# A change to a kernel

A Trainium2 kernel in raw Bass. Each change is traced through the code before it is run; then its result is given, and at the end why.

## The kernel

This version passes the check below. Parts that the changes do not touch are left out, as marked.

~~~python
from contextlib import ExitStack
import concourse.bass as bass
from concourse import mybir
F32 = mybir.dt.float32
BF16 = mybir.dt.bfloat16
I32 = mybir.dt.int32
ALU = mybir.AluOpType
ACT = mybir.ActivationFunctionType
X = mybir.AxisListType.X
P = 128
BIG = 1.0e30
NODE_BITS = 13
# ... lines 13 to 19 left out
        self.heads, self.rank, _ = q.shape
        self.hidden = w1.shape[1]
        self.experts0 = wd.shape[0]
        self.experts1, _, self.hidden1 = w1x.shape
        self.edges = edge_index.shape[1]
        self.nodes = self.rows * self.steps
        self.cols = self.nodes // P
        self.tiles = self.steps // P
        self.per_part = self.edges // P
        self.group_t = 64
# ... lines 30 to 33 left out
class Core:
    def __init__(self, nc, ctx):
        self.nc, self.ctx = nc, ctx
        self.sems = {}
    def sb(self, name, shape, dt=F32, ctx=None):
        return (ctx or self.ctx).enter_context(self.nc.sbuf_tensor(name, shape, dt))
    def ps(self, name, shape, ctx):
        return ctx.enter_context(self.nc.psum_tensor(name, shape, F32))
    def sem(self, name):
        assert name not in self.sems
        self.sems[name] = self.ctx.enter_context(self.nc.semaphore(name))
        return self.sems[name]
    def dram(self, name, shape, dt=F32):
        return self.nc.dram_tensor(name, shape, dt, kind="Internal").ap()
    def clear(self, sems, gathers=()):
        with self.nc.Block() as block:
            @block.sync
            def _(sp):
                for s in sems:
                    sp.sem_clear(s)
            @block.gpsimd
            def _(pool):
                for s in gathers:
                    pool.dma_reset(range(s.num, s.num + 1))
                    pool.sem_clear(s)
# ... lines 59 to 61 left out
def load_weights(core, s, m, w):
    nc = core.nc
    H, R, D = s.heads, s.rank, s.dim
# ... lines 65 to 68 left out
    sb = core.sb
# ... lines 70 to 86 left out
    m.w1x = sb("w1x", [D, n1, s.hidden1])
    m.b1x = sb("b1x", [P, n1])
    m.w2x = sb("w2x", [P, n1, D])
    m.b2x = sb("b2x", [P, n1, D])
    m.first_slot = sb("first_slot", [P, 8])
    m.minus_half = sb("minus_half", [P, s.cols])
    m.iota_t = sb("iota_t", [P, 8], I32)
    m.part_sign = sb("part_sign", [P, 1])
    m.query = sb("query", [P, s.rows, s.query_cols], I32)
    m.tok = sb("tok", [P, s.cols], I32)
# ... lines 97 to 102 left out
    with ExitStack() as ctx:
# ... lines 104 to 107 left out
        tok_in = sb("tok_in", [s.cols, P], I32, ctx)
        tok_f = sb("tok_f", [s.cols, P], F32, ctx)
        pidx = sb("pidx", [P, 1], I32, ctx)
        turn_ps = core.ps("turn_ps", [P, 8, 512], ctx)
        with nc.Block() as block:
            @block.sync
            def _(sp):
# ... lines 115 to 121 left out
                for i, a in enumerate((w["L1_ffn_att_src"], w["L1_ffn_att_dst"])):
                    sp.dma_start(att[:, i, :, :].rearrange("p a b -> p (a b)"),
                                 a.rearrange("(o h) e -> o (h e)", o=1).to_broadcast([D, 16])).then_inc(raw_in, 16)
# ... lines 125 to 129 left out
                sp.dma_start(m.w1x[:], w["L1_ffn_W1"].rearrange("e d f -> d e f")).then_inc(weights_in, 16)
                sp.dma_start(m.w2x[:], w["L1_ffn_W2"].rearrange("e f d -> f e d")).then_inc(weights_in, 16)
                rows = ((m.bg[:], w["L0_ffn_bg"]), (m.bgat[:], w["L1_ffn_b_gat"]), (m.gamma[:], w["L1_ffn_ln_gamma"]),
                        (m.beta[:], w["L1_ffn_ln_beta"]))
                for to, a in rows:
                    sp.dma_start(to, a.rearrange("(o n) -> o n", o=1).to_broadcast([P, a.shape[0]])).then_inc(weights_in, 16)
                for to, a in ((m.bd, w["L0_ffn_bd"]), (m.b2x, w["L1_ffn_b2"])):
                    sp.dma_start(to[:].rearrange("p e d -> p (e d)"),
                                 a.rearrange("(o e) d -> o (e d)", o=1).to_broadcast([P, a.shape[0] * D])).then_inc(weights_in, 16)
                with nc.allow_non_contiguous_dma(reason="bias columns, a few hundred elements"):
                    sp.dma_start(m.b1[:], w["L0_ffn_b1"].rearrange("(c p) -> p c", p=P)).then_inc(weights_in, 16)
                    sp.dma_start(m.b1x[:], w["L1_ffn_b1"].rearrange("e p -> p e")).then_inc(weights_in, 16)
                sp.wait_ge(weights_in, 16 * (6 + hc + 4 + 2 + 2 - 1))
            @block.gpsimd
            def _(pool):
                pool.memset(m.ident[:], 0.0)
                pool.memset(m.minus_half[:], -0.5)
                pool.iota(m.iota_t[:], [[-1, 8]], base=8, channel_multiplier=0)
                pool.iota(pidx[:], [[0, 1]], base=0, channel_multiplier=1)
                pool.iota(m.query[:], [[P * s.query_cols, s.rows], [P, s.query_cols]], base=0, channel_multiplier=1)
                pool.drain()
                pool.affine_select(out=m.ident[:], in_=m.ident[:], compare_op=ALU.not_equal, fill=1.0, base=0,
                                   pattern=[[-1, P]], channel_multiplier=1).then_inc(ident_made, 1)
            @block.tensor
            def _(pe):
                pe.wait_ge(ident_made, 1)
                pe.wait_ge(toks_float, 1)
                pe.wait_ge(raw_in, 16 * (2 * groups + 7))
                n = 0
                for i in range(2):
                    for g in range(groups):
                        pe.transpose(turn_ps[0:D, n, 0:P], qraw[:, i, g, :], m.ident[:]).then_inc(turned, 1)
                        n += 1
                for i in range(3):
                    pe.transpose(turn_ps[0:D, n, 0:D], raw1[:, i, :], m.ident[0:D, 0:D]).then_inc(turned, 1)
                    n += 1
                pe.transpose(turn_ps[:, n, 0:s.cols], tok_f[:], m.ident[0:s.cols, 0:s.cols]).then_inc(turned, 1)
            @block.vector
            def _(v):
                v.wait_ge(raw_in, 16 * (2 * groups + 7))
                v.tensor_copy(tok_f[:], tok_in[:]).then_inc(toks_float, 1)
                v.tensor_tensor(prod[:], att[:], m.wnode[:, 0:16].rearrange("p (h e) -> p h e", h=4)[:, None, :, :].to_broadcast([D, 2, 4, 4]), ALU.mult)
# ... lines 172 to 188 left out
                v.tensor_copy(m.tok[:], turn_ps[:, n, 0:s.cols])
def embed_and_sort(core, s, m, w):
    nc = core.nc
    D = s.dim
    parts = 125
    per = s.vocab // parts
    smooth = core.dram("smooth", [s.vocab, D])
    m.keys = core.dram("keys", [s.edges // 32, 32], I32)
# ... lines 197 to 202 stand in the diff
    table_in = core.sem("table_in")
    pair_summed = core.sem("pair_summed")
# ... lines 205 to 217 left out
    with ExitStack() as ctx:
        halo = core.sb("halo", [parts, per + 4, D], F32, ctx)
        pair = core.sb("pair", [parts, per, D], F32, ctx)
        acc = core.sb("acc", [parts, per, D], F32, ctx)
        ends = core.sb("ends", [P, 2, F], I32, ctx)
# ... lines 223 to 228 stand in the diff
            @block.sync
            def _(sp):
# ... lines 231 to 233 left out
                sp.dma_start(halo[1:parts, 0:2, :], rows[0:parts - 1, per - 2:per, :]).then_inc(table_in, 16)
                sp.dma_start(halo[0:parts - 1, per + 2:per + 4, :], rows[1:parts, 0:2, :]).then_inc(table_in, 16)
# ... lines 236 to 241 stand in the diff
                sp.dma_start(m.keys.rearrange("(p b) f -> p (b f)", p=P), ibuf[0]).then_inc(keys_out, 16)
                sp.dma_start(m.keys_before[1:s.edges + 1].rearrange("(p f) -> p f", p=P), ibuf[0]).then_inc(keys_out, 16)
                sp.dma_start(m.keys_before[0:1].rearrange("(o n) -> o n", o=1), sentinel[:]).then_inc(keys_out, 16)
                sp.dma_start(m.pivots, first[:].bitcast(I32)).then_inc(keys_out, 16)
                with nc.allow_non_contiguous_dma(reason="one key a partition"):
                    sp.dma_start(m.pivot_row.rearrange("o p -> p o"), first[:, 0:1].bitcast(I32)).then_inc(pivot_in, 16)
                sp.wait_ge(pivot_in, 16)
# ... lines 249 to 254 stand in the diff
                pool.tensor_tensor(pair[:], halo[:, 1:per + 1, :], halo[:, 3:per + 3, :], ALU.add).then_inc(pair_summed, 1)
                pool.wait_ge(smooth_out, 16)
                for c in range(s.cols):
                    gather(pool, m.h[:, c, :], smooth, m.tok[:, c:c + 1]).then_inc(tokens_in, 16)
                pool.wait_ge(tokens_in, 16 * s.cols)
            @block.tensor
            def _(pe):
                cur = 1
                for t in range(TURNS):
                    pe.wait_ge(ready_to_turn, t + 1)
                    if t:
                        pe.wait_ge(half_copied, 2 * t)
                    src = m.turn_src[t]
                    for k in range(16):
                        last = pe.transpose(turn_ps[:, k // 4, (k % 4) * P:(k % 4 + 1) * P],
                                            buf[src][:, k * P:(k + 1) * P], m.ident[:])
                    last.then_inc(turn_made, 1)
            @block.scalar
            def _(act):
                for t in range(TURNS):
                    act.wait_ge(turn_made, t + 1)
                    act.copy(buf[1 - m.turn_src[t]][:, F // 2:F], turn_ps[:, 2:4, :].rearrange("p a b -> p (a b)")).then_inc(half_copied, 1)
# ... lines 277 to 282 stand in the diff
                v.tensor_scalar(ibuf[1], dst, s.nodes, NODE_BITS + 1, ALU.bitwise_and, ALU.logical_shift_left)
                v.drain()
# ... lines 285 to 311 left out
                def turn():
                    t = state["turn"]
                    v.nop().then_inc(ready_to_turn, 1)
# ... lines 315 to 319 left out
                free_bits = F.bit_length() - 1
# ... lines 321 to 349 left out
                v.nop().then_inc(sorted_, 1)
def turn_sources(s):
    free_bits, part_bits, cur, out = s.per_part.bit_length() - 1, 7, 0, []
# ... lines 353 to 361 left out
class Attention:
    def __init__(self, core, s, tag, heads, rank, mem, ps):
        self.s, self.heads, self.rank, self.mem, self.ps = s, heads, rank, mem, ps
        sem = core.sem
# ... lines 366 to 376 left out
    def tensor(self, pe, qb, kb, qT, kT, values):
        s, T = self.s, self.s.tiles
        K = self.rank + 1
        half = s.steps // 2
        n_max = [0]
        def max_tile(h, c):
            for u in range(2):
# ... lines 384 to 386 left out
                pe.matmul(self.ps.lo[:, n % 2, :], qb(h)[:, c * P:(c + 1) * P], kb(h)[:, u * half:(u + 1) * half],
                          start=True, stop=True).then_inc(self.max_scored, 1)
                n_max[0] += 1
        def shift_row(h):
            pe.wait_ge(self.shift_ready, h + 1)
            for c in range(T):
                last = pe.matmul(self.ps.lo[0:1, c // 4, (c % 4) * P:(c % 4 + 1) * P], self.mem.shift[:, h % 2, c:c + 1],
                                 self.mem.ident[:], start=True, stop=True)
            last.then_inc(self.shift_turned, 1)
        def score(h, c):
# ... lines 397 to 401 left out
            for u in range(2):
                last = pe.matmul(self.ps.mid[:, n % 2, u * half:(u + 1) * half], kT(h)[0:K, c * P:(c + 1) * P],
                                 qT(h)[0:K, u * half:(u + 1) * half], start=True, stop=True)
            last.then_inc(self.scored, 1)
        def weigh(h, c):
# ... lines 407 to 410 left out
            for i in range(T):
                last = pe.matmul(self.ps.hi[:, i // 4, (i % 4) * 65:(i % 4 + 1) * 65],
                                 self.mem.probs[:, n % 3, i * P:(i + 1) * P], values(h, c),
                                 start=(c == 0 and i % 4 == 0), stop=(c == T - 1), skip_group_check=True)
            last.then_inc(self.weighted, 1)
# ... lines 416 to 435 left out
    def vector(self, v, qT, residual, scale):
# ... lines 437 to 448 left out
        def add(h):
# ... lines 450 to 462 left out
            v.nop().then_inc(self.head_added, 1)
# ... lines 464 to 470 left out
def tower(core, s, m, w):
    nc = core.nc
    T, D, H, R = s.tiles, s.dim, s.heads, s.rank
    half = s.steps // 2
# ... lines 475 to 477 left out
    NE = s.experts0
    QC = s.query_cols
    m.x4T = core.sb("x4T", [D, s.nodes])
    m.node = core.sb("node", [P, s.cols, 24])
    m.starts = core.sb("starts", [P, s.rows, QC])
    sem = core.sem
# ... lines 484 to 489 left out
    with ExitStack() as ctx:
        sb = lambda name, shape, dt=F32: core.sb("tw_" + name, shape, dt, ctx)
# ... lines 492 to 504 left out
        HT = qT[:, 2:2 + hc, :]
# ... lines 506 to 522 left out
        ps = Store()
        ps.lo = core.ps("lo", [P, 2, 512], ctx)
        ps.mid = core.ps("mid", [P, 2, 1024], ctx)
        ps.hi = core.ps("hi", [P, 2, 512], ctx)
        a0 = Attention(core, s, "a0", H, R, mem, ps)
        a1 = Attention(core, s, "a1", 1, D, mem, ps)
        with nc.Block() as block:
            @block.vector
            def _(v):
                v.memset(kT[R:R + 1, :, :], 1.0)
                v.memset(k1T[D:D + 1, :], 1.0)
                v.memset(V[:, :, :, 64:65], 1.0)
        with nc.Fori(0, s.rows) as b:
            cols = bass.ts(b, T)
            with nc.Block() as block:
                @block.gpsimd
                def _(pool):
                    def inverse_root(n):
                        pool.wait_ge(q["lnd"], n)
                        pool.drain()
                        pool.tensor_scalar(stat[:, 2, :], stat[:, 1, :], 1.0 / D, 1e-5, ALU.mult, ALU.add)
                        pool.drain()
                        pool.tensor_tensor(stat[:, 3, :], stat[:, 2, :], m.minus_half[:, 0:T], ALU.pow).then_inc(q["powed"], 1)
                    inverse_root(1)
                    pool.wait_ge(q["piv_ready"], 1)
                    for j in range(QC):
                        gather(pool, piv2[:, j, :], m.pivots, row_i[:, j:j + 1]).then_inc(piv_in, 16)
                    pool.wait_ge(q["blk_ready"], 1)
                    for j in range(QC):
                        gather(pool, blk[:, j, :], m.keys, blk_i[:, j:j + 1]).then_inc(blk_in, 16)
                    pool.wait_ge(piv_in, 16 * QC)
                    pool.wait_ge(blk_in, 16 * QC)
                    for n in range(2, 5):
                        inverse_root(n)
                @block.tensor
                def _(pe):
                    def turn(n, slot, free):
# ... lines 560 to 562 left out
                        for c in range(T):
                            last = pe.transpose(ps.mid[0:D, slot, c * P:(c + 1) * P], xln[:, c, :], m.ident[:])
                        last.then_inc(q["turned"], 1)
                    def wide(out, left, right):
                        for u in range(2):
                            last = pe.matmul(out[:, u * half:(u + 1) * half], left, right[:, u * half:(u + 1) * half],
# ... lines 569 to 594 left out
                    for c in range(T):
                        for k in range(hc):
                            last = pe.matmul(ps.lo[:, 0, c * NE:(c + 1) * NE], HT[:, k, c * P:(c + 1) * P], m.wg[:, k, :],
                                             start=(k == 0), stop=(k == hc - 1))
                    last.then_inc(q["gate_scored"], 1)
                    for c in range(T):
                        if c >= 2:
                            pe.wait_ge(q["routed_taken"], c - 1)
                        for k in range(hc):
                            last = pe.matmul(ps.hi[:, c % 2, :], HT[:, k, c * P:(c + 1) * P],
                                             m.wd[:, k, :, :].rearrange("p e d -> p (e d)"), start=(k == 0), stop=(k == hc - 1))
                        last.then_inc(q["routed_scored"], 1)
# ... lines 607 to 610 left out
                    for c in range(T):
                        last = pe.matmul(ps.hi[:, 0, c * D:(c + 1) * D], xT[:, c * P:(c + 1) * P], m.wv1T[:], start=True, stop=True)
                    last.then_inc(q["v_scored"], 1)
# ... lines 614 to 619 left out
                    for c in range(T):
                        last = pe.matmul(ps.hi[:, 0, c * 24:(c + 1) * 24], xT[:, c * P:(c + 1) * P], m.wnode[:], start=True, stop=True)
                    last.then_inc(q["nodes_scored"], 1)
                @block.scalar
                def _(act):
                    def take_turn(n):
                        act.wait_ge(q["turned"], n)
                        act.copy(xT[:], ps.mid[0:D, 0, :]).then_inc(q["turn_taken"], 1)
                    take_turn(1)
                    for n in range(2 * groups):
# ... lines 630 to 633 left out
                        act.copy(staged[:, n % 2, :], ps.mid[:, n % 2, :]).then_inc(q["staged"], 1)
                        act.drain()
                        for j in range(per // 2):
                            last = act.copy(to[0:R, per * (n // 2) + j, :], staged[R * j:R * j + R, n % 2, :])
                        last.then_inc(q["a_took"], 1)
# ... lines 639 to 641 left out
                    for c in range(hc):
                        act.wait_ge(q["hidden_scored"], c + 1)
                        act.activation(HT[:, c, :], ps.mid[:, c % 2, :], ACT.Gelu, bias=m.b1[:, c:c + 1]).then_inc(q["hidden_taken"], 1)
# ... lines 645 to 647 left out
                    for n, to in enumerate((q1T, k1T)):
                        act.wait_ge(q["projected"], 2 * groups + n + 1)
                        act.copy(to[0:D, :], ps.mid[0:D, 1 - n, :]).then_inc(q["staged"], 1)
# ... lines 651 to 655 left out
                def _(v):
                    res = m.h[:, cols, :]
                    def norm(n):
# ... lines 659 to 662 left out
                        v.tensor_tensor(xln[:], res, stat[:, 0, :, None].to_broadcast([P, T, D]), ALU.subtract)
# ... lines 664 to 668 left out
                        v.nop().then_inc(q["lnd"], 1)
                        v.wait_ge(q["powed"], n)
                        v.tensor_tensor(xln[:], xln[:], stat[:, 3, :, None].to_broadcast([P, T, D]), ALU.mult).then_inc(q["normed"], 1)
                    query = m.query[:, bass.ts(b, 1), :].rearrange("p a b -> p (a b)")
                    v.tensor_tensor(cmp[:], m.pivot1[:].bitcast(F32)[:, None, :].to_broadcast([P, QC, P]),
                                    query.bitcast(F32)[:, :, None].to_broadcast([P, QC, P]), ALU.is_lt)
# ... lines 675 to 681 left out
                    for n in range(2 * groups):
# ... lines 683 to 685 left out
                        for j in range(per // 2, per):
                            last = v.tensor_copy(to[0:R, per * (n // 2) + j, :], staged[R * j:R * j + R, n % 2, :])
                        last.then_inc(q["v_took"], 1)
# ... lines 689 to 692 left out
                    v.tensor_tensor(cmp[:, :, 0:64], piv2[:].bitcast(F32), query.bitcast(F32)[:, :, None].to_broadcast([P, QC, 64]), ALU.is_lt)
# ... lines 694 to 703 left out
                    v.tensor_tensor(cmp[:, :, 0:32], blk[:].bitcast(F32), query.bitcast(F32)[:, :, None].to_broadcast([P, QC, 32]), ALU.is_lt)
# ... lines 705 to 707 left out
                    v.scalar_tensor_tensor(m.starts[:, bass.ts(b, 1), :].rearrange("p a b -> p (a b)"), where[:, 1, :], 32.0,
# ... lines 709 to 711 left out
                    v.tensor_tensor(logit[:], ps.lo[:, 0, 0:T * NE].rearrange("p (c e) -> p c e", e=NE),
                                    m.bg[:, None, :].to_broadcast([P, T, NE]), ALU.add)
# ... lines 714 to 716 left out
                    v.tensor_tensor(logit[:], logit[:], small[:, 0, :, None].to_broadcast([P, T, NE]), ALU.subtract)
                    v.drain()
                    v.nop().then_inc(q["logits_ready"], 1)
# ... lines 720 to 724 left out
                    v.tensor_tensor(logit[:], logit[:], small[:, 1, :, None].to_broadcast([P, T, NE]), ALU.mult)
# ... lines 726 to 728 left out
                    v.tensor_tensor(gate[:], logit[:], small[:, 2, :, None].to_broadcast([P, T, NE]), ALU.is_equal)
                    v.drain()
                    v.tensor_tensor(gate[:], gate[:], m.first_slot[:, None, 0:NE].to_broadcast([P, T, NE]), ALU.mult)
# ... lines 732 to 734 left out
                    v.tensor_tensor(gate[:], gate[:], small[:, 3, :, None].to_broadcast([P, T, NE]), ALU.is_equal)
# ... lines 736 to 738 left out
                    for c in range(T):
# ... lines 740 to 742 left out
                        v.tensor_tensor(mixed[:, c % 2, :, :], mixed[:, c % 2, :, :], gate[:, c, :, None].to_broadcast([P, NE, D]), ALU.mult)
# ... lines 744 to 749 left out
                    for n, (to, of) in enumerate(((qb, q1T), (kb, k1T))):
                        v.wait_ge(q["staged"], 2 * groups + n + 1)
                        v.tensor_copy(to[0:D, 0, :], of[0:D, :]).then_inc(q["v_took"], 1)
# ... lines 753 to 757 left out
                    v.tensor_copy(m.node[:, cols, :], ps.hi[:, 0, 0:T * 24].rearrange("p (c f) -> p c f", f=24))
            core.clear(list(q.values()) + a0.sems + a1.sems, (piv_in, blk_in))
def node_tables(core, s, m):
    nc = core.nc
    C = s.cols
# ... lines 763 to 776 stand in the diff
    starts_read = sem("starts_read")
    runs_turned = sem("runs_turned")
    place_ready = sem("place_ready")
    scattered = sem("scattered")
    NQ = s.rows * s.query_cols
# ... lines 782 to 788 stand in the diff
        place_i = sb("place_i", [P, C], I32)
        empty = sb("empty", [P, C])
        ps = core.ps("nt_ps", [P, 4, 512], ctx)
# ... lines 792 to 798 stand in the diff
                    v.memset(rows[:, :, 5 * h + 4:5 * h + 5], 1.0)
                v.tensor_copy(rows[:, :, 20:24], m.node[:, :, 16:20])
                v.drain()
                v.nop().then_inc(rows_built, 1)
# ... lines 803 to 806 left out
                v.tensor_copy(m.begin[:].rearrange("p i c -> p (i c)"), ps[:, 1, 0:2 * C])
                v.tensor_copy(m.after[:].rearrange("p i c -> p (i c)"), ps[:, 1, 2 * C:4 * C])
                v.drain()
                v.tensor_tensor(empty[:], m.begin[:, 0, :], m.after[:, 0, :], ALU.is_equal)
                v.drain()
# ... lines 812 to 817 stand in the diff
                pe.transpose(ps[:, 0, 0:P], flat[:, 0:P], m.ident[:])
                pe.transpose(ps[0:NQ - P, 0, P:2 * P], flat[:, P:NQ], m.ident[:]).then_inc(starts_turned, 1)
                pe.wait_ge(starts_read, 32)
                pe.transpose(ps[:, 1, 0:2 * C], line[:, 0, :], m.ident[:])
                pe.transpose(ps[:, 1, 2 * C:4 * C], line[:, 1, :], m.ident[:]).then_inc(runs_turned, 1)
# ... lines 823 to 831 stand in the diff
                sp.dma_start(start_line[0:P * P].rearrange("(c p) -> c p", p=P), startsT[:, 0, :]).then_inc(starts_written, 16)
                sp.dma_start(start_line[P * P:NQ * P].rearrange("(c p) -> c p", p=P), startsT[0:NQ - P, 1, :]).then_inc(starts_written, 16)
                sp.wait_ge(starts_written, 32)
                sp.dma_start(line[:, 0, :], start_line[0:2 * s.nodes].rearrange("(c p) -> c p", p=P)).then_inc(starts_read, 16)
                sp.dma_start(line[:, 1, :], start_line[1:2 * s.nodes + 1].rearrange("(c p) -> c p", p=P)).then_inc(starts_read, 16)
                sp.wait_ge(written, 32)
                sp.dma_start(m.last_row[:], m.table[s.nodes - 1:s.nodes, :].to_broadcast([P, 24])).then_inc(written, 16)
                sp.wait_ge(written, 48)
# ... lines 840 to 846 stand in the diff
                                            oob_is_err=False).then_inc(scattered, 16)
                pool.wait_ge(scattered, 16 * C)
def edges(core, s, m, w):
    nc = core.nc
# ... lines 851 to 857 stand in the diff
    m.expert = core.sb("expert", [P, s.cols, NX, D])
    sem = core.sem
# ... lines 860 to 863 left out
    gathered = sem("ed_gathered")
    row_dst_in = sem("ed_row_dst_in")
# ... lines 866 to 868 left out
    hid_scored = sem("ed_hid_scored")
# ... lines 870 to 876 stand in the diff
        before = sb("before", [P, TT], I32)
        src = sb("src", [P, TT], I32)
        run = sb("run", [P, 2, TT], I32)
        row_dst = sb("row_dst", [P, 1], I32)
# ... lines 881 to 896 left out
        acc = sb("acc", [P, 20, TT])
# ... lines 898 to 907 stand in the diff
                    sp.dma_start(key[:], m.keys.rearrange("(g p a) f -> g p (a f)", g=G, p=P)[bass.ts(g, 1)].rearrange("o p t -> (o p) t")).then_inc(keys_in, 16)
                    sp.dma_start(before[:], m.keys_before[0:s.edges].rearrange("(g p t) -> g p t", g=G, p=P)[bass.ts(g, 1)].rearrange("o p t -> (o p) t")).then_inc(keys_in, 16)
                    sp.dma_start(fill[:], m.dst_line.rearrange("(g p t) f -> g p t f", g=G, p=P)[bass.ts(g, 1)].rearrange("o p t f -> (o p) t f")).then_inc(fills_in, 16)
                    sp.wait_ge(row_built, 1)
                    sp.dma_start(m.results.rearrange("(g p t) f -> g p t f", g=G, p=P)[bass.ts(g, 1)].rearrange("o p t f -> (o p) t f"), rowout[:]).then_inc(stored, 16)
                    sp.wait_ge(stored, 16)
                @block.gpsimd
                def _(pool):
                    pool.wait_ge(src_ready, 1)
                    gather(pool, row_fill[:], m.dst_table, row_dst[:]).then_inc(row_dst_in, 16)
                    for t in range(TT):
# ... lines 919 to 943 stand in the diff
                                   arg[:, 1, :, None, :].to_broadcast([P, 4, 5, TT]), ACT.Exp).then_inc(exped, 1)
                @block.vector
                def _(v):
                    v.wait_ge(keys_in, 32)
                    v.tensor_scalar(src[:], key[:], s.nodes - 1, None, ALU.bitwise_and)
                    v.tensor_scalar(run[:, 0, :], key[:], NODE_BITS, None, ALU.logical_shift_right)
                    v.tensor_scalar(run[:, 1, :], before[:], NODE_BITS, None, ALU.logical_shift_right)
# ... lines 951 to 953 left out
                    v.nop().then_inc(src_ready, 1)
# ... lines 955 to 959 left out
                    v.tensor_scalar(m.row_open[:, bass.ts(g, 1)], one[:, 0:1], -BIG, None, ALU.mult)
# ... lines 961 to 964 left out
                    v.tensor_copy(carry4[:], carry[:, None, :].to_broadcast([P, 4, TT]))
# ... lines 966 to 968 left out
                    v.tensor_scalar(reset[:], carry4[:], BIG, -BIG, ALU.mult, ALU.add)
                    v.wait_ge(row_dst_in, 16)
                    v.scalar_tensor_tensor(fillT[:, :, 0], row_fill[:], one[:, 1:2], fillT[:, :, 0], ALU.mult, ALU.add)
# ... lines 972 to 980 stand in the diff
                    v.drain()
                    v.scalar_tensor_tensor(flat(e), flat(z), 0.2, flat(z), ALU.mult, ALU.max)
# ... lines 983 to 991 left out
                    v.nop().then_inc(logits_ready, 1)
                    v.wait_ge(exped, 1)
                    v.tensor_tensor(msg[:].rearrange("p (h f) t -> p h f t", f=5),
                                    got[:, :, 0:20].rearrange("p t (h f) -> p h f t", f=5),
                                    weight[:, :, None, :].to_broadcast([P, 4, 5, TT]), ALU.mult)
# ... lines 997 to 1001 left out
                    v.tensor_copy(m.row_sum[:, bass.ts(g, 1), :], acc[:, :, TT - 1:TT].rearrange("p f o -> p o f"))
                    v.tensor_copy(m.row_max[:, bass.ts(g, 1), :], mx[:, :, TT - 1:TT].rearrange("p f o -> p o f"))
# ... lines 1004 to 1010 stand in the diff
    rows = G * P
    carried = core.dram("carried", [rows + 1, 24])
    sem = core.sem
# ... lines 1014 to 1030 left out
    with ExitStack() as ctx:
        sb = lambda name, shape, dt=F32: core.sb("fi_" + name, shape, dt, ctx)
        value = [sb(f"value{i}", [P, C, 24]) for i in range(2)]
        place = sb("place", [P, 3, C])
        place_i = sb("place_i", [P, 3, C], I32)
        with ExitStack() as ctx2:
            sb2 = lambda name, shape, dt=F32: core.sb("fi_" + name, shape, dt, ctx2)
            pack = sb2("pack", [P, G, 96])
            sums = m.x4T[0:20, 0:rows]
            maxs = m.x4T[0:20, rows:2 * rows]
            decay = sb2("decay", [20, rows])
            chain = sb2("chain", [20, rows])
            carry = sb2("carry", [P, G, 24])
# ... lines 1044 to 1047 left out
            rounds = G // per_round
            with nc.Block() as block:
                @block.sync
                def _(sp):
                    sp.wait_ge(carry_built, 1)
                    sp.dma_start(carried[0:1, :], zero[:]).then_inc(carry_out, 16)
                    sp.dma_start(carried[1:rows + 1, :].rearrange("(g p) f -> p g f", p=P), carry[:]).then_inc(carry_out, 16)
                    sp.wait_ge(carry_out, 32)
                @block.gpsimd
                def _(pool):
                    pool.wait_ge(place_ready, 1)
                    for c in range(C):
                        gather(pool, value[0][:, c, :], m.results, place_i[:, 0, c:c + 1]).then_inc(runs_in, 16)
                    pool.wait_ge(carry_out, 32)
                    for c in range(C):
                        gather(pool, value[1][:, c, :], carried, place_i[:, 1, c:c + 1]).then_inc(carries_in, 16)
                    pool.wait_ge(runs_in, 16 * C)
                    pool.wait_ge(carries_in, 16 * C)
                @block.tensor
                def _(pe):
                    pe.wait_ge(packed, 1)
                    for r in range(rounds):
                        if r >= 2:
                            pe.wait_ge(v_taken, r - 1)
                            pe.wait_ge(a_taken, r - 1)
                        for i in range(per_round):
                            last = pe.transpose(ps[0:96, 2 * (r % 2) + i // 4, (i % 4) * P:(i % 4 + 1) * P],
                                                pack[:, r * per_round + i, :], m.ident[:])
                        last.then_inc(turned, 1)
                    pe.wait_ge(chained, 1)
                    for i, of in enumerate((sums, chain)):
                        for g in range(G):
                            last = pe.transpose(ps_back[:, 2 * i + g // 16, (g % 16) * 20:(g % 16 + 1) * 20],
                                                of[:, g * P:(g + 1) * P], m.ident[0:20, 0:20])
                    last.then_inc(turned_back, 1)
                @block.scalar
                def _(act):
                    for r in range(rounds):
                        act.wait_ge(turned, r + 1)
                        act.wait_ge(v_taken, r + 1)
                        span = slice(r * per_round * P, (r + 1) * per_round * P)
                        bank = ps[:, 2 * (r % 2):2 * (r % 2) + 2, :].rearrange("p a b -> p (a b)")
                        act.copy(sums[:, span], bank[0:20, :]).then_inc(a_taken, 1)
                    act.wait_ge(exp_wanted, 1)
                    act.activation(maxs, maxs, ACT.Exp)
                    act.activation(decay[:], decay[:], ACT.Exp).then_inc(exped, 1)
                @block.vector
                def _(v):
# ... lines 1096 to 1100 left out
                    v.tensor_copy(pack[:, :, 0:20], m.row_sum[:])
                    v.tensor_copy(pack[:, :, 32:52].rearrange("p g (h f) -> p g h f", f=5), m.row_max[:, :, :, None].to_broadcast([P, G, 4, 5]))
                    v.tensor_copy(pack[:, :, 64:84], m.row_open[:, :, None].to_broadcast([P, G, 20]))
                    v.drain()
                    v.nop().then_inc(packed, 1)
                    v.tensor_scalar(place_i[:, 1, :], place_i[:, 0, :], TT.bit_length() - 1, None, ALU.logical_shift_right)
                    v.drain()
                    v.tensor_scalar(place_i[:, 2, :], place_i[:, 1, :], TT.bit_length() - 1, None, ALU.logical_shift_left)
                    v.nop().then_inc(place_ready, 1)
# ... lines 1110 to 1125 left out
                    v.nop().then_inc(exp_wanted, 1)
# ... lines 1127 to 1132 left out
                    v.nop().then_inc(chained, 1)
# ... lines 1134 to 1139 left out
                    v.nop().then_inc(carry_built, 1)
        logit = sb("logit", [P, 4, C, 4])
        mask = sb("mask", [P, 3, C])
        count = sb("count", [P, C])
# ... lines 1144 to 1153 left out
        last = sb("last", [P, 4, 5])
        chunk = 8
        mix = sb("mix", [P, chunk, D])
        with nc.Block() as block:
            @block.gpsimd
            def _(pool):
                pool.wait_ge(variance, 1)
                pool.drain()
                pool.tensor_scalar(stat[:, 2, :], stat[:, 1, :], 1.0 / 16, 1e-5, ALU.mult, ALU.add)
                pool.drain()
                pool.tensor_tensor(stat[:, 3, :], stat[:, 2, :], m.minus_half[:, 0:C], ALU.pow).then_inc(powed, 1)
            @block.scalar
            def _(act):
                act.wait_ge(exp_wanted, 2)
                act.activation(logit[:], logit[:], ACT.Exp).then_inc(exped, 1)
                act.wait_ge(exp_wanted, 3)
                act.activation(best[:, 2, :], best[:, 1, :], ACT.Exp).then_inc(exped, 1)
            @block.sync
            def _(sp):
                n_out = C // chunk
                rows_out = out.rearrange("b t d -> (b t) d").rearrange("(c p) d -> p c d", p=P)
                for i in range(n_out):
                    sp.wait_ge(out_ready, i + 1)
                    sp.dma_start(rows_out[:, i * chunk:(i + 1) * chunk, :], m.h[:, i * chunk:(i + 1) * chunk, :]).then_inc(out_stored, 16)
                sp.wait_ge(out_stored, 16 * n_out)
            @block.vector
            def _(v):
# ... lines 1181 to 1207 left out
                v.nop().then_inc(exp_wanted, 1)
# ... lines 1209 to 1244 left out
                v.nop().then_inc(variance, 1)
# ... lines 1246 to 1272 left out
                v.nop().then_inc(exp_wanted, 1)
# ... lines 1274 to 1284 left out
                for i in range(C // chunk):
                    cols = slice(i * chunk, (i + 1) * chunk)
# ... lines 1287 to 1291 left out
                    v.tensor_tensor(m.h[:, cols, :], m.h[:, cols, :], mix[:], ALU.add).then_inc(out_ready, 1)
def build(nc, w, out):
    with ExitStack() as ctx:
        core = Core(nc, ctx)
# ... lines 1296 to 1304 left out
def kernel(**inputs):
# ... lines 1306 to 1315 left out
    shape = tuple(inputs["x"].shape) + (inputs["L0_tok_emb"].shape[1],)
# ... lines 1317 to 1320 left out
~~~

## The check

Each version is built for the chip and then run in the instruction-level simulator with its race detector on. The run must end, and the outputs must be finite and agree with the reference within bounds. A version can fail by a data race, a semaphore race, a deadlock, NaN or inf, wrong values, a read of memory that it has not written, or a refusal by the build. The simulator fills memory that was never written with NaN and refuses most reads of bytes that still belong to an earlier tile.

## Change 1, to the kernel above

~~~diff
--- before.py
+++ after.py
@@ -197,6 +197,12 @@
     m.keys_before = core.dram("keys_before", [s.edges + P], I32)
     m.pivot_row = core.dram("pivot_row", [1, P], I32)
     m.pivots = core.dram("pivots", [P, 64], I32)
+    m.results = core.dram("results", [s.edges, 24])
+    m.dst_line = core.dram("dst_line", [s.edges, 4])
+    blank = [a.rearrange("(p r) f -> p (r f)", p=P) for a in (m.results, m.dst_line)]
+    piece = 2048
+    zero_made = core.sem("zero_made")
+    blanked = core.sem("blanked")
     m.h = core.sb("h", [P, s.cols, D])
     m.pivot1 = core.sb("pivot1", [P, P], I32)
     F = s.per_part
@@ -223,6 +229,7 @@
         buf = [core.sb(f"sort{i}", [P, F], F32, ctx) for i in range(2)]
         ibuf = [b[:].bitcast(I32) for b in buf]
         first = core.sb("first", [P, 64], F32, ctx)
+        zeros = core.sb("zeros", [P, piece], F32, ctx)
         sentinel = core.sb("sentinel", [1, 1], I32, ctx)
         turn_ps = core.ps("sort_ps", [P, 4, 512], ctx)
         with nc.Block() as block:
@@ -236,6 +243,10 @@
                 for r in range(2):
                     sp.dma_start(halo[0:1, r, :], w["L0_tok_emb"][0:1, :]).then_inc(table_in, 16)
                     sp.dma_start(halo[parts - 1:parts, per + 2 + r, :], w["L0_tok_emb"][s.vocab - 1:s.vocab, :]).then_inc(table_in, 16)
+                sp.wait_ge(zero_made, 1)
+                for table in blank:
+                    for i in range(table.shape[1] // piece):
+                        sp.dma_start(table[:, i * piece:(i + 1) * piece], zeros[:]).then_inc(blanked, 16)
                 sp.wait_ge(smoothed, 1)
                 sp.dma_start(smooth.rearrange("(p r) d -> p r d", p=parts), acc[:]).then_inc(smooth_out, 16)
                 sp.wait_ge(sorted_, 1)
@@ -249,6 +260,7 @@
                 sp.dma_start(m.pivot1[:], m.pivot_row.to_broadcast([P, P])).then_inc(pivot_in, 16)
                 sp.wait_ge(pivot_in, 32)
                 sp.wait_ge(keys_out, 64)
+                sp.wait_ge(blanked, 16 * sum(table.shape[1] // piece for table in blank))
             @block.gpsimd
             def _(pool):
                 pool.wait_ge(table_in, 16 * 7)
@@ -277,6 +289,7 @@
             @block.vector
             def _(v):
                 v.memset(sentinel[:], 0)
+                v.memset(zeros[:], 0.0).then_inc(zero_made, 1)
                 v.wait_ge(edges_in, 16)
                 src, dst = ends[:, 0, :], ends[:, 1, :]
                 v.tensor_scalar(ibuf[0], src, s.nodes - 1, None, ALU.is_ge)
@@ -763,14 +776,13 @@
     m.table = core.dram("table", [s.nodes, 24])
     m.dst_table = core.dram("dst_table", [s.nodes, 4])
     start_line = core.dram("start_line", [s.rows * s.query_cols * P])
-    m.dst_line = core.dram("dst_line", [s.edges, 4])
     m.begin = core.sb("begin", [P, 2, C])
     m.after = core.sb("after", [P, 2, C])
     m.last_row = core.sb("last_row", [P, 24])
+    m.active = core.sb("active", [P, 1], I32)
     sem = core.sem
     rows_built = sem("rows_built")
     written = sem("tables_written")
-    zeroed = sem("line_zeroed")
     starts_turned = sem("starts_turned")
     starts_placed = sem("starts_placed")
     starts_written = sem("starts_written")
@@ -782,7 +794,6 @@
     with ExitStack() as ctx:
         sb = lambda name, shape, dt=F32: core.sb("nt_" + name, shape, dt, ctx)
         rows = sb("rows", [P, C, 24])
-        zeros = sb("zeros", [P, 1024])
         startsT = sb("startsT", [P, 2, P])
         line = sb("line", [2 * C, 2, P])
         place = sb("place", [P, C])
@@ -792,7 +803,6 @@
         with nc.Block() as block:
             @block.vector
             def _(v):
-                v.memset(zeros[:], 0.0).then_inc(rows_built, 1)
                 heads = rows[:, :, 0:20].rearrange("p c (h f) -> p c h f", f=5)
                 for h in range(4):
                     v.tensor_copy(rows[:, :, 5 * h:5 * h + 4], m.node[:, :, 4 * h:4 * h + 4])
@@ -812,6 +822,11 @@
                 v.scalar_tensor_tensor(place[:], empty[:], 2.0 * s.edges, m.begin[:, 0, :], ALU.mult, ALU.add)
                 v.drain()
                 v.tensor_copy(place_i[:], place[:]).then_inc(place_ready, 1)
+                v.tensor_copy(m.active[:], m.begin[:, 1, 0:1])
+                v.drain()
+                v.tensor_scalar(m.active[:], m.active[:], P * s.group_t - 1, None, ALU.add)
+                v.drain()
+                v.tensor_scalar(m.active[:], m.active[:], (P * s.group_t).bit_length() - 1, None, ALU.logical_shift_right)
             @block.tensor
             def _(pe):
                 flat = m.starts[:].rearrange("p b j -> p (b j)")
@@ -823,9 +838,6 @@
             @block.sync
             def _(sp):
                 sp.wait_ge(rows_built, 1)
-                for i in range(8):
-                    sp.dma_start(m.dst_line.rearrange("(i p r) f -> i p (r f)", i=8, p=P)[i], zeros[:]).then_inc(zeroed, 16)
-                sp.wait_ge(rows_built, 2)
                 sp.dma_start(m.table.rearrange("(c p) f -> p c f", p=P), rows[:]).then_inc(written, 16)
                 sp.dma_start(m.dst_table.rearrange("(c p) f -> p c f", p=P), m.node[:, :, 20:24]).then_inc(written, 16)
                 sp.wait_ge(starts_placed, 1)
@@ -840,7 +852,6 @@
             @block.gpsimd
             def _(pool):
                 pool.wait_ge(place_ready, 1)
-                pool.wait_ge(zeroed, 16 * 8)
                 for c in range(C):
                     pool.indirect_dma_start(out=m.dst_line, out_offset=bass.IndirectOffsetOnAxis(ap=place_i[:, c:c + 1], axis=0),
                                             in_=m.node[:, c, 20:24], in_offset=None, bounds_check=s.edges - 1,
@@ -851,7 +862,6 @@
     TT, G = s.group_t, s.groups
     NX = s.experts1
     D = s.dim
-    m.results = core.dram("results", [s.edges, 24])
     m.row_sum = core.sb("row_sum", [P, G, 20])
     m.row_max = core.sb("row_max", [P, G, 4])
     m.row_open = core.sb("row_open", [P, G])
@@ -870,7 +880,10 @@
     hid_taken = sem("ed_hid_taken")
     exp_scored = sem("ed_exp_scored")
     tokens_copied = sem("ed_tokens_copied")
-    CPG = s.cols // G
+    base = 8
+    CPG = s.cols // base
+    half = CPG // 2
+    exp_taken = sem("ed_exp_taken")
     with ExitStack() as ctx:
         sb = lambda name, shape, dt=F32: core.sb("ed_" + name, shape, dt, ctx)
         key = sb("key", [P, TT], I32)
@@ -898,10 +911,10 @@
         rowout = sb("rowout", [P, TT, 24])
         one = sb("one", [P, 4])
         hidden_in = sb("hidden_in", [D, CPG * P])
-        hid = sb("hid", [P, NX, CPG * P])
+        hid = sb("hid", [P, 2, NX, half * P])
         ps_h = core.ps("ed_ps_h", [P, NX, 512], ctx)
-        ps_y = core.ps("ed_ps_y", [P, 2, 512], ctx)
-        with nc.Fori(0, G) as g:
+        ps_y = core.ps("ed_ps_y", [P, half, 512], ctx)
+        def round_(g, with_experts):
             with nc.Block() as block:
                 @block.sync
                 def _(sp):
@@ -919,25 +932,38 @@
                         gather(pool, got[:, t, :], m.table, src[:, t:t + 1]).then_inc(gathered, 16)
                     pool.wait_ge(row_dst_in, 16)
                     pool.wait_ge(gathered, 16 * TT)
-                @block.tensor
-                def _(pe):
-                    pe.wait_ge(tokens_copied, 1)
-                    for k in range(NX):
-                        last = pe.matmul(ps_h[:, k, 0:CPG * P], m.w1x[:, k, :], hidden_in[:], start=True, stop=True)
-                    last.then_inc(hid_scored, 1)
-                    pe.wait_ge(hid_taken, 1)
-                    for c in range(CPG):
-                        for k in range(NX):
-                            last = pe.matmul(ps_y[:, c, k * D:(k + 1) * D], hid[:, k, c * P:(c + 1) * P], m.w2x[:, k, :],
-                                             start=True, stop=True)
-                    last.then_inc(exp_scored, 1)
+                if with_experts:
+                    @block.tensor
+                    def _(pe):
+                        pe.wait_ge(tokens_copied, 1)
+                        for u in range(2):
+                            if u:
+                                pe.wait_ge(hid_taken, u)
+                            for k in range(NX):
+                                last = pe.matmul(ps_h[:, k, :], m.w1x[:, k, :], hidden_in[:, u * half * P:(u + 1) * half * P],
+                                                 start=True, stop=True)
+                            last.then_inc(hid_scored, 1)
+                            pe.wait_ge(hid_taken, u + 1)
+                            if u:
+                                pe.wait_ge(exp_taken, u)
+                            for c in range(half):
+                                for k in range(NX):
+                                    last = pe.matmul(ps_y[:, c, k * D:(k + 1) * D], hid[:, u, k, c * P:(c + 1) * P], m.w2x[:, k, :],
+                                                     start=True, stop=True)
+                            last.then_inc(exp_scored, 1)
+                else:
+                    @block.tensor
+                    def _(pe):
+                        pe.nop()
                 @block.scalar
                 def _(act):
-                    act.copy(hidden_in[:], m.x4T[:, bass.ts(g, CPG * P)]).then_inc(tokens_copied, 1)
-                    act.wait_ge(hid_scored, 1)
-                    for k in range(NX):
-                        last = act.activation(hid[:, k, :], ps_h[:, k, 0:CPG * P], ACT.Gelu, bias=m.b1x[:, k:k + 1])
-                    last.then_inc(hid_taken, 1)
+                    if with_experts:
+                        act.copy(hidden_in[:], m.x4T[:, bass.ts(g, CPG * P)]).then_inc(tokens_copied, 1)
+                        for u in range(2):
+                            act.wait_ge(hid_scored, u + 1)
+                            for k in range(NX):
+                                last = act.activation(hid[:, u, k, :], ps_h[:, k, :], ACT.Gelu, bias=m.b1x[:, k:k + 1])
+                            last.then_inc(hid_taken, 1)
                     act.wait_ge(logits_ready, 1)
                     act.activation(weight[:], arg[:, 0], ACT.Exp)
                     act.activation(decay[:].rearrange("p (h f) t -> p h f t", f=5),
@@ -972,9 +998,12 @@
                     v.drain()
                     flat = lambda a: a[:].rearrange("p h t -> p (h t)")
                     v.tensor_tensor_scan(flat(dstT), flat(carry4), flat(fillT), 0.0, ALU.mult, ALU.add)
-                    v.wait_ge(exp_scored, 1)
-                    v.tensor_tensor(m.expert[:, bass.ts(g, CPG), :, :].rearrange("p c e d -> p c (e d)"), ps_y[:, :, 0:NX * D],
-                                    m.b2x[:].rearrange("p e d -> p (e d)")[:, None, :].to_broadcast([P, CPG, NX * D]), ALU.add)
+                    if with_experts:
+                        for u in range(2):
+                            v.wait_ge(exp_scored, u + 1)
+                            v.tensor_tensor(m.expert[:, bass.ds(g * CPG + u * half, half), :, :].rearrange("p c e d -> p c (e d)"),
+                                            ps_y[:, :, 0:NX * D],
+                                            m.b2x[:].rearrange("p e d -> p (e d)")[:, None, :].to_broadcast([P, half, NX * D]), ALU.add).then_inc(exp_taken, 1)
                     v.drain()
                     v.wait_ge(gathered, 16 * TT)
                     v.tensor_tensor(z[:], dstT[:], got[:, :, 20:24].rearrange("p t f -> p f t"), ALU.add)
@@ -1004,7 +1033,21 @@
                     v.drain()
                     v.nop().then_inc(row_built, 1)
             core.clear([keys_in, fills_in, stored, src_ready, logits_ready, exped, row_built, hid_scored,
-                        hid_taken, exp_scored, tokens_copied], (row_dst_in, gathered))
+                        hid_taken, exp_scored, exp_taken, tokens_copied], (row_dst_in, gathered))
+        with nc.Block() as block:
+            @block.vector
+            def _(v):
+                v.memset(m.row_sum[:], 0.0)
+                v.memset(m.row_max[:], -BIG)
+                v.memset(m.row_open[:], 0.0)
+        active = nc.values_load(m.active[0:1, 0:1], min_val=0, max_val=G,
+                                skip_runtime_bounds_check_because="a count of edges over the edges of a group")
+        with nc.Fori(0, base) as g:
+            round_(g, True)
+        with nc.Fori(base, G) as g:
+            with nc.If(g < active):
+                round_(g, False)
+            nc.end_ifs()
 def finish(core, s, m, w, out):
     nc = core.nc
     G, C, D, NX, TT = s.groups, s.cols, s.dim, s.experts1, s.group_t
~~~

### Trace

1. The diff, hunk by hunk.
- H1: `results` and `dst_line` are declared in `embed_and_sort`; new views `blank`, `piece = 2048`, semaphores `zero_made`, `blanked`.
- H2: SBUF `zeros` [128, 2048] fp32.
- H3, H4: SP blanks both tables after `zero_made`; final wait on `blanked`.
- H5: VectorE memset of `zeros`, +1 on `zero_made`.
- H6 to H8: `node_tables` loses `dst_line`, `zeroed`, `zeros` and one `rows_built` increment; new `m.active` [128, 1] int32.
- H9: three VectorE ops compute `m.active`.
- H10, H11: the zeroing DMAs, `wait_ge(rows_built, 2)` and `wait_ge(zeroed, 128)` go.
- H12, H13: `results` declaration removed; `CPG = cols // 8`, `half`, semaphore `exp_taken`.
- H14: `hid` [128, 2, NX, half·128], `ps_y` [128, half, 512]; the loop body becomes `round_`.
- H15 to H17: the expert work runs in two halves on TensorE, ScalarE, VectorE.
- H18: `exp_taken` cleared; memsets of `row_sum`, `row_max`, `row_open`; `values_load`; two loops, the second under `nc.If`.

2. Sizes. The sort turns 16 blocks of 128 columns, so F = 2048 and edges = 262144. The old zeroing agrees: 8·128·1024 = 262144·4. Groups hold 128·64 = 8192 edges, so G = 32, matching `g // 16` in `ps_back`. `line` is [2C, 2, P] and is transposed with the full `ident`, so C = 64 and nodes = 8192 = 2^13. New CPG = 8, half = 4; old CPG = 2 matches the old `ps_y` [P, 2, 512].

3. Does the blanking cover both tables? `results` gives 2048·24 = 49152 columns, 24 pieces; `dst_line` gives 8192 columns, 4 pieces. Both divide exactly. The 28 DMAs add 448, and the wait is `16 * sum(...)` = 448, the full count. The DMAs read `zeros` after `wait_ge(zero_made, 1)`, whose increment sits on the memset itself. The memset precedes `wait_ge(edges_in, 16)`, so no cycle forms. The final wait keeps `zeros` alive until the reads end and replaces the dropped `zeroed` wait before the scatter, several blocks later.

4. `rows_built`. One increment remains, on the nop after `v.drain()`. The kept `sp.wait_ge(rows_built, 1)` now guards the `m.table` store, and only that increment meets it. The count is consistent.

5. `m.active`. `m.begin` is written at printed line 803, followed by a drain. The copy casts fp32 to int32; drains separate the three dependent ops. The add runs on values up to 262144 + 8191, below 2^24, where the Trainium skill (VectorE: DVE Perf Modes) says integer operands are exact. The shift is `8192.bit_length() - 1` = 13, so active = ceil(count / 8192) ≤ 32, inside `max_val=G`. The shift on int32 has the form used on `key`. The last op has no drain behind it; the `values_load` comes after two block ends, the same boundary that orders the memsets of `kT` before the tower loop.

6. Which entry is `m.begin[:, 1, 0:1]` on partition 0? `line[:, 0, :]` holds `start_line[c·128 + p]` for c in 0..127; after the transpose, column i·64 + c on partition p is entry i·8192 + c·128 + p. Partition 0, i = 1, c = 0 is entry 8192. The key moves the bit `dst & s.nodes` up by `NODE_BITS + 1`, and `src >= nodes - 1` is flagged as well; the lines combining them are left out. Entry 8192 is the number of keys that sort before run 8192.

7. Are rows in skipped groups read later? `finish` gathers `m.results` at `place_i[:, 0, :]`; the lines forming it are left out. `m.begin` has a second half (runs 8192 to 16383), and `node_tables` scatters `dst_line` only for `m.begin[:, 0, :]`. A gather landing in a skipped group reads the blanked zeros, so no unwritten read arises. For groups ≥ active, `row_sum` = 0, `row_max` = −BIG, `row_open` = 0 come from the new memsets. The skipped groups lie after every first-half run in sort order, so a forward carry cannot bring them into those runs. Whether `finish` needs `results` of second-half runs cannot be settled from the printed lines.

8. PSUM space and banks. `b2x` rows of NX·D fit 512 columns, and `logit` [P, 4, C, 4] is not decisive for NX. `ps_h` takes NX banks and `ps_y` 4; the total fits 8 banks for NX ≤ 4. The value of NX is not printed; with 16 node features split among experts it is not derivable here. Each first matmul writes `ps_h[:, k, :]`, 512 columns from half·128 = 512 moving columns: one bank each. SBUF growth with NX = 4: `hid` from 4 KiB to 16 KiB, `hidden_in` from 1 to 4 KiB, `zeros` 8 KiB in the sort; the totals cannot be formed.

9. Expert pipeline, trip g = 0.
- u = 0: PE waits `tokens_copied` ≥ 1, writes `ps_h`, `hid_scored` = 1. ACT reads `ps_h`, writes `hid[:, 0]`, `hid_taken` = 1. PE waits for it, writes `ps_y`, `exp_scored` = 1.
- u = 1: PE waits `hid_taken` ≥ 1 before overwriting `ps_h`; ACT's reads are over. `hid_scored` = 2, ACT writes `hid[:, 1]`, a different slot from the one PE read, `hid_taken` = 2.
- PE waits `exp_taken` ≥ 1, raised by the VectorE add that read `ps_y`, before overwriting it; `exp_scored` = 2; VectorE reads, `exp_taken` = 2.
A single increment on the last matmul is sound, since the Trainium skill (PSUM — Partial Sum Buffer) states that matmuls complete in program order. The last-activation increment rests on the ScalarE queue, which that page calls strict FIFO. Every matmul has `start=True, stop=True`, so nothing accumulates across cleared bits.

10. Cycle? ACT waits `logits_ready` only after both halves. VectorE reaches `exp_scored` before `logits_ready`, needing only the loads and `row_dst_in`. PE's `exp_taken` wait is met by VectorE's u = 0 add, which needs only PE's earlier work. The chain has no loop.

11. Indices. g = 0: expert columns 0..3 and 4..7, `x4T` 0..1023. g = 3: 24..27, 28..31, `x4T` 3072..4095. g = 7: 56..59, 60..63, `x4T` 7168..8191. All 64 columns are written once, and `hidden_in` half u matches columns g·8 + 4u. The two VectorE adds write disjoint columns.

12. Clears. `exp_taken` joins the list; `core.clear` keeps its indentation and runs inside `round_`, after the block. `exp_taken` ends at 2 with one wait at 1, met only by the first increment. In rounds 8..31 the expert semaphores stay 0 with no waiter, and a skipped round leaves all at 0. `zero_made` and `blanked` are used once. Tile names are allocated outside `round_`, so calling it twice allocates nothing again.

13. Control flow. `g < active` gates whole blocks on all engines, TensorE included. On `values_load` and `nc.end_ifs` the Trainium skill does not say. If active < 8, the first loop still runs groups 0..7 as before.

14. Weighing. No printed line gives a race, an unwritten read or a cycle. The open risks are, in order, wrong values if second-half runs matter (step 7), then a build refusal over space or the new control flow (steps 8, 13). None follows from printed code. The riskiest new access is the overwrite of `ps_y` at u = 1, closed by `pe.wait_ge(exp_taken, u)`. The version is expected to pass.

Verdict before the run: it passes the check (chance of passing: 62 in 100).

### Result

The version passed the check.

## Why change 1 passed

A near version failed with a data race:

~~~text
RaceCondition: Single-core race (core 0)
READ(ed_dstT) without proper synchronization with prior op WRITE(ed_dstT) which is DVE instruction #3126, but this READ is only synchronized with DVE instructions through #3125.
Prior Instruction I-4855 : DVE TensorScalarPtr out=[dt.float32@ed_dstT_set:[[256, 128], [1, 256]]] in=[dt.float32@ed_carry4_set:[[256, 128], [1, 256]], 0, dt.float32@ed_fillT_set:[[256, 128], [1, 256]]] op0=AluOpType.mult reverse0=False op1=AluOpType.add reverse1=False apply_transpose=False is_tensor_scalar_addr=False is_scalar_tensor_tensor=True is_tensor_tensor_scan=True negate_second_output=False 
[cut]
~~~

From that version to this one (the hunks that bear on the fault; 13 others are left out):

~~~diff
--- before.py
+++ after.py
@@ -997,5 +1005,5 @@
                                             ps_y[:, :, 0:NX * D],
                                             m.b2x[:].rearrange("p e d -> p (e d)")[:, None, :].to_broadcast([P, half, NX * D]), ALU.add).then_inc(exp_taken, 1)
-                        v.drain()
+                    v.drain()
                     v.wait_ge(gathered, 16 * TT)
                     v.tensor_tensor(z[:], dstT[:], got[:, :, 20:24].rearrange("p t f -> p f t"), ALU.add)
~~~

The weak place is the VectorE pair around the new `if with_experts:`. `v.tensor_tensor_scan(flat(dstT), ...)` writes `dstT`, and `v.tensor_tensor(z[:], dstT[:], ...)` reads it. In `round_(g, False)` the expert adds vanish, so only `v.drain()` and `v.wait_ge(gathered, 16 * TT)` stand between the two. That wait counts gather DMAs and says nothing about the scan.

This version keeps `v.drain()` outside the `if`, unconditional as in the original kernel, so both kinds of round drain before the read. The near version indented it into the `if`, which covered expert rounds only. Its message names the writer: I-4855, `is_tensor_tensor_scan=True`, output `ed_dstT` of 256 = 4·64 elements per partition, DVE instruction #3126, with the read synchronized only through #3125. The reader is cut from the message; it is likely the add into `z` in a round without experts.

The rule comes from the Trainium skill (VectorE: DVE Perf Modes): two consecutive VectorE ops are not safe for read-after-write, and the automatic pipeline flush does not fence the data. The Trainium skill (PSUM — Partial Sum Buffer) states that a drain instruction waits for the engine to go idle. Message and skill agree. Behaviour on the chip: not run.

The trace in hindsight. The outcome was reached without examining the deciding place: no step traced VectorE in `round_(g, False)` or the `v.drain()` after the scan. Steps 3, 4, 9 and 12 closed real but different risks; step 14 ranked the `ps_y` overwrite riskiest.

False: step 1, "H15 to H17" and "H18": the diff has 17 hunks, expert work in 15 and 16, the clears in 17. Step 5, "written at printed line 803": that line is left out; the `m.begin` copy follows the left-out span.

Steps 6 and 7 rested on left-out lines, step 8 on an unprinted NX, step 13 on unknown builder behaviour. The pass settles space, build and values for these inputs, in the simulator only.

To carry over. When part of an engine's stream is put under a Python `if`, trace the branch that omits it and check which instructions become neighbours. A `v.drain()` between a VectorE write and its read must stay outside the condition when both of them are outside it and nothing else orders them.
